# A change to a kernel

A Trainium2 kernel in raw Bass. Each change is traced through the code before it is run; then its result is given, and at the end why.

## The inputs

The reference program's inputs, by name, type and shape:

~~~text
x: float32 [4, 512, 128]
ctx_1024: float32 [4, 32, 128]
L0_xattn_Wq: float32 [128, 128]
L0_xattn_Wk: float32 [128, 128]
L0_xattn_Wv: float32 [128, 128]
L0_xattn_gru_wih: float32 [384, 128]
L0_xattn_gru_whh: float32 [384, 128]
L0_xattn_gru_bih: float32 [384]
L0_xattn_gru_bhh: float32 [384]
L0_xattn_slot_norm_w: float32 [128]
L0_xattn_input_norm_w: float32 [128]
L0_ffn_Wg: float32 [128, 8]
L0_ffn_W1: float32 [8, 128, 512]
L0_ffn_W2: float32 [8, 512, 128]
~~~

## The kernel

This version passes the check below. Parts that the changes do not touch are left out, as marked.

~~~python
import concourse.bass as bass
from concourse import mybir
from contextlib import ExitStack
def slot_attention_and_switch_ffn(
    nc: bass.Bass,
    x: bass.AP,
    ctx_in: bass.AP,
    Wq: bass.AP,
    Wk: bass.AP,
    Wv: bass.AP,
    wih: bass.AP,
    whh: bass.AP,
# ... lines 13 to 20 left out
):
# ... lines 22 to 27 left out
    P = 128
    B, N, D = x.shape
    M = ctx_in.shape[1]
    G3 = wih.shape[0]
    E = Wg.shape[1]
    H = W1.shape[2]
    CAP = N // E
    NG = 2
    BG = B // NG
    C = N // P
    CG = BG * C
    J = H // P
    NP = E // 2
# ... lines 41 to 47 stand in the diff
    HALVES = ITERS * NG
    EPS_RMS = 1e-6
    EPS_ATT = 1e-6
    EPS_LN = 1e-5
    SCALE = float(D) ** -0.5
    STEPS = NG * NP
    DROPPED = 1024.0
    ctx = ExitStack()
    with ctx:
        def sb(name, shape, dt=f32):
            return ctx.enter_context(nc.sbuf_tensor(name, shape, dt))
        def sem(name):
            return ctx.enter_context(nc.semaphore(name))
        def sems(name, n):
            return [sem(f"{name}{i}") for i in range(n)]
        x_tok = sb("x_tok", [P, B * C, D])
        xn_tok = sb("xn_tok", [P, B * C, D])
        xT = sb("xT", [P, B, N])
        h = sb("h", [P, B, N])
        h2 = sb("h2", [P, B, N])
        Wq_t = sb("Wq_t", [P, D])
        bias_rows = sb("bias_rows", [6, D])
        norm_rows = sb("norm_rows", [2, D])
        cols = sb("cols", [P, 8])
        half_b = sb("half_b", [P, 3])
        Wg_t = sb("Wg_t", [P, E])
        Wg_c = sb("Wg_c", [P, E])
        WkvT = sb("WkvT", [P, 2, D])
        wihT = sb("wihT", [P, G3])
        whhT = sb("whhT", [P, G3])
        PnT = sb("PnT", [P, B * M])
        kvT = sb("kvT", [P, 2, B * M])
        Msc = sb("Msc", [P, B * M])
        VW = [sb(f"VW{g}", [P, G3]) for g in range(NG)]
        W1_t = sb("W1_t", [P, E, H])
        W2_t = sb("W2_t", [P, E, J, D])
        ident = sb("ident", [P, P])
        ident_r = sb("ident_r", [P, P], f32r)
        center = sb("center", [P, P])
        mean_w = sb("mean_w", [P, M])
        fold = sb("fold", [P, P])
        tri = sb("tri", [P, P], bf16)
        ones_b = sb("ones_b", [P, P], bf16)
        slot_iota = sb("slot_iota", [P, N])
        pair_iota = sb("pair_iota", [P, NP])
        rev = sb("rev", [P, CG, E])
# ... lines 94 to 101 left out
        mse = [sb(f"mse{g}", [P, NB]) for g in range(NG)]
        rho = [sb(f"rho{g}", [P, NB]) for g in range(NG)]
        rhoT = [sb(f"rhoT{g}", [P, NH]) for g in range(NG)]
        sc = [sb(f"sc{g}", [P, NH]) for g in range(NG)]
        smax = [sb(f"smax{g}", [P, 1]) for g in range(NG)]
        nmax = [sb(f"nmax{g}", [P, 1]) for g in range(NG)]
        omax = [sb(f"omax{g}", [KG, 1]) for g in range(NG)]
        esum = [sb(f"esum{g}", [P, 1]) for g in range(NG)]
        einv = [sb(f"einv{g}", [P, 1]) for g in range(NG)]
# ... lines 111 to 113 left out
        attn = [sb(f"attn{g}", [P, NH]) for g in range(NG)]
        msT = attn
        r_b = sb("r_b", [P, B, N])
        z_b = sb("z_b", [P, B, N])
        q_b = sb("q_b", [P, B, N])
        n_b = sb("n_b", [P, B, N])
        d_b = sb("d_b", [P, B, N])
        wih_t = n_b[:, 0, 0:G3].rearrange("p (a d) -> p a d", d=D)
        whh_t = n_b[:, 1, 0:G3].rearrange("p (a d) -> p a d", d=D)
        Wk_t, Wv_t = n_b[:, 2, 0:D], n_b[:, 2, D:2 * D]
        ctx_t, ctx_n, ctx_sq = (n_b[:, 3, k * D:(k + 1) * D] for k in range(3))
        lg = sb("lg", [P, B * C, E])
        lmax = sb("lmax", [P, B * C])
        lex = sb("lex", [P, B * C, E])
        lsum = sb("lsum", [P, B * C])
        gate = sb("gate", [P, B * C])
        first = sb("first", [P, B * C, E])
        fmax = sb("fmax", [P, B * C])
        mask = sb("mask", [P, B * C, E], bf16)
        mpos = sb("mpos", [P, B * C, E])
        posr = sb("posr", [P, B * C])
        over = sb("over", [P, B * C])
        slot0 = sb("slot0", [P, B * C])
        slot = sb("slot", [P, B * C])
        slot_r = sb("slot_r", [P, B * C], f32r)
# ... lines 139 to 158 stand in the diff
        gate_bank = [ps[:, 2 * i:2 * i + 2, :] for i in range(BG)]
        RV = [a[:, :, 0:NH] for a in gate_bank]
        HV = [a[:, :, NH:N] for a in gate_bank]
        ZV = [ps[:, 2 * (BG + i):2 * (BG + i) + 2, 0:NH] for i in range(BG)]
        sc_ps, ms_ps = bank[4][:, NH:N], bank[5][:, NH:N]
        sum_ps, den_ps = bank[6][:, NH:NH + 1], bank[7][:, NH:N]
        acc_bank = [bank[4], bank[5]]
        back2_bank = [bank[4], bank[5], bank[0], bank[1]]
        choice_bank = [bank[6], bank[0]]
        row_bank = [bank[4], bank[5]]
        disp_bank = [bank[2], bank[3], bank[0], bank[1]]
        x_bank = [bank[6], bank[7]]
        norm_bank = [ps[:, 6, :], ps[:, 7, :], ps[:, 6, :], None]
        late_x_bank = [bank[1], bank[0]]
# ... lines 173 to 192 stand in the diff
        x2T, x2P, x2st, x2mv, x2rs, x2nm, x2ln, x2c, xhi, xlv = (
# ... lines 194 to 202 stand in the diff
        def halves(a):
            return a.rearrange("p (f n) -> p f n", f=2)
        @block.sync
        def _(sp):
            def load_x(b):
                sp.dma_start(x_tok[:, b * C:(b + 1) * C, :],
                             x[b].rearrange("(c p) d -> p c d", p=P)).then_inc(x_in[b], 16)
# ... lines 210 to 213 left out
            sp.dma_start(bias_rows[0:3, :], bih.rearrange("(a d) -> a d", d=D)).then_inc(bias_in, 16)
            sp.dma_start(bias_rows[3:6, :], bhh.rearrange("(a d) -> a d", d=D)).then_inc(bias_in, 16)
# ... lines 216 to 222 left out
            for k in range(NP):
# ... lines 224 to 226 left out
            for b in range(B - 1):
                sp.wait_ge(fin, C * (b + 1))
                sp.dma_start(out[b].rearrange("(c p) d -> p c d", p=P),
                             res[:, b, :].rearrange("p (c d) -> p c d", d=D)).then_inc(out_done, 16)
            for k in range(2):
                cs = slice(2 * k, 2 * k + 2)
                sp.wait_ge(fin, C * (B - 1) + 2 * k + 2)
                sp.dma_start(out[B - 1].rearrange("(c p) d -> p c d", p=P)[:, cs, :],
                             res[:, B - 1, :].rearrange("p (c d) -> p c d", d=D)[:, cs, :]).then_inc(out_done, 16)
            sp.wait_ge(out_done, 16 * (B + 1))
        @block.gpsimd
        def _(pool):
            nc.gpsimd.memset(ident[:, :], 0.0).then_inc(pool_set, 1)
            nc.gpsimd.memset(tri[:, :], 1.0).then_inc(pool_set, 1)
            pool.wait_ge(pool_set, 2)
            nc.gpsimd.affine_select(out=ident[:, :], in_=ident[:, :], compare_op=ALU.not_equal, fill=1.0,
# ... lines 243 to 245 left out
            nc.gpsimd.iota(slot_iota[:, :], [[1, N]], base=0, channel_multiplier=0,
                           allow_small_or_imprecise_dtypes=True).then_inc(pool_set, 1)
            nc.gpsimd.iota(pair_iota[:, :], [[P, NP]], base=0, channel_multiplier=1,
                           allow_small_or_imprecise_dtypes=True).then_inc(pool_set, 1)
            nc.gpsimd.iota(rev[:, :, :], [[0, CG], [-1, E]], base=E, channel_multiplier=0,
                           allow_small_or_imprecise_dtypes=True).then_inc(pool_set, 1)
            pool.wait_ge(pool_set, 4)
            for k in range(2):
                nc.gpsimd.tensor_copy(fold[:, k * KG:(k + 1) * KG], ident[:, 0:KG]).then_inc(fold_set, 1)
            pool.wait_ge(fold_set, 2)
            for k in range(2):
                nc.gpsimd.tensor_tensor(fold[:, k * KG:(k + 1) * KG], fold[:, k * KG:(k + 1) * KG],
                                        ident[:, KG:P], ALU.add).then_inc(fold_set, 1)
            pool.wait_ge(dve_set, 3)
            pool.wait_ge(cssq, 1)
            nc.gpsimd.tensor_scalar(rho_c[:, :], ssq[:, :], 1.0 / D, EPS_RMS, ALU.mult, ALU.add).then_inc(crho, 1)
            pool.wait_ge(crho, 1)
            nc.gpsimd.tensor_tensor(rho_c[:, :], rho_c[:, :], mhalf[:, 0:1], ALU.pow).then_inc(crho, 1)
            def x_rstd(b):
                cs = slice(b * C, (b + 1) * C)
# ... lines 266 to 271 left out
            def rho_step(g, t):
                s = S[g]
                pool.wait_ge(s["msT"], t + 1)
                nc.gpsimd.tensor_scalar(mse[g][:, :], msT[g][:, :].rearrange("p (j q) -> p j q", q=SQ)[:, :, 0],
                                        1.0, EPS_RMS, ALU.mult, ALU.add).then_inc(s["mse"], 1)
                pool.wait_ge(s["mse"], t + 1)
                nc.gpsimd.tensor_tensor(rho[g][:, :], mse[g][:, :], mhalf[:, 0:NB], ALU.pow).then_inc(s["rho"], 1)
            def x2_rstd(b):
                cs = slice(b * C, (b + 1) * C)
# ... lines 281 to 285 left out
            rho_step(0, 0)
            x_rstd(3)
            for half in range(HALVES - 1):
                ot, og = divmod(half + 1, NG)
                rho_step(og, ot)
            for b in range(B):
                x2_rstd(b)
# ... lines 293 to 302 stand in the diff
            fetch_rows(0)
            fetch_rows(1)
        @block.scalar
        def _(act):
            act.dma_start(ctx_t[:, :], ctx_in.rearrange("b m d -> (b m) d")).then_inc(ctx_in_s, 16)
            act.dma_start(norm_rows[0:1, :], slot_w.rearrange("(a d) -> a d", d=D)).then_inc(norms_in, 16)
            act.dma_start(norm_rows[1:2, :], input_w.rearrange("(a d) -> a d", d=D)).then_inc(norms_in, 16)
# ... lines 310 to 312 left out
            nc.scalar.activation(ident_r[:, :], ident[:, :], ACT.Copy)
            def x_out(b):
                act.wait_ge(xTp, b + 1)
                nc.scalar.activation(xT[:, b, :], (x_bank[b] if b < 2 else late_x_bank[b - 2])[:, :],
                                     ACT.Copy).then_inc(xTc, 1)
# ... lines 318 to 320 left out
            nc.scalar.activation(WkvT[:, :, :], bank[0][:, 0:2 * P].rearrange("p (a d) -> p a d", d=D),
                                 ACT.Copy).then_inc(wtr_c, 1)
            act.wait_ge(wtr, 4)
            nc.scalar.activation(whhT[:, 0:2 * D], bank[1][:, 0:2 * D], ACT.Copy, scale=0.5)
            nc.scalar.activation(whhT[:, 2 * D:G3], bank[1][:, 2 * D:G3], ACT.Copy, scale=0.25).then_inc(wtr_c, 1)
            nc.scalar.activation(cols[:, 0:6], bank[1][:, G3:G3 + 6], ACT.Copy).then_inc(wtr_c, 1)
            act.wait_ge(kv_p, 1)
            nc.scalar.activation(kvT[:, :, :], bank[0][:, 0:2 * B * M].rearrange("p (a m) -> p a m", a=2),
                                 ACT.Copy).then_inc(kv_c, 1)
            def square(g, i, t):
                s, b = S[g], batch(g, i)
                act.wait_ge(s["h_ready"], BG * t + i + 1)
                nc.scalar.activation(h2[:, b, :], h[:, b, :], ACT.Square, scale=0.5).then_inc(s["sq"], 1)
            def first_slots(b):
                act.wait_ge(xnT, b + 1)
                if b < 3:
                    nc.scalar.activation(h[:, b, :], norm_bank[b], ACT.Copy, scale=2.0).then_inc(S[b // BG]["h_ready"], 1)
                else:
                    nc.scalar.activation(halves(h[:, b, :]), ZV[0], ACT.Copy, scale=2.0).then_inc(S[b // BG]["h_ready"], 1)
            def vw_out(g):
                act.wait_ge(vw_p, g + 1)
                nc.scalar.activation(VW[g][:, :], vw_bank[g][:, 0:G3], ACT.Copy).then_inc(vw_c, 1)
            def wih_out():
                act.wait_ge(wtr, 5)
                nc.scalar.activation(wihT[:, :], bank[2][:, 0:G3], ACT.Copy).then_inc(wtr_c, 1)
            def exps(g, t):
                s = S[g]
                act.wait_ge(s["nmax"], t + 1)
                nc.scalar.activation(ex[g][:, :], sc[g][:, :], ACT.Exp, bias=nmax[g][:, 0:1],
                                     accum_out=esum[g][:, 0:1]).then_inc(s["exp"], 1)
            def reset(g, i, t):
                s, b, k = S[g], batch(g, i), BG * t + i + 1
                act.wait_ge(s["rh"], k)
                nc.scalar.activation(halves(r_b[:, b, :]), RV[i], ACT.Tanh, bias=half_b[:, 0:1],
                                     scale=0.5).then_inc(s["tr"], 1)
            def bias_n(g, i, t):
                s, k = S[g], BG * t + i + 1
                act.wait_ge(s["hn"], k)
                nc.scalar.activation(HV[i], HV[i], ACT.Identity, bias=half_b[:, 2:3]).then_inc(s["hb"], 1)
# ... lines 360 to 365 stand in the diff
                s, b, k = S[g], batch(g, i), BG * t + i + 1
                act.wait_ge(s["xn"], k)
                nc.scalar.activation(halves(n_b[:, b, :]), HV[i], ACT.Tanh, bias=cols[:, 2:3]).then_inc(s["n"], 1)
            def x2_out(b):
                cs = slice(b * C, (b + 1) * C)
                act.wait_ge(x2P, b + 1)
                nc.scalar.activation(x2_tok[:, cs, :], back2_bank[b][:, :].rearrange("p (c d) -> p c d", d=D),
                                     ACT.Copy).then_inc(x2c, 1)
# ... lines 374 to 378 left out
            def x_high(b):
                cs = slice(b * C, (b + 1) * C)
                act.wait_ge(x2ln, (b + 1) * C)
                nc.scalar.activation(x_hi[:, cs, :], xln[:, cs, :], ACT.Copy).then_inc(xhi, 1)
            def gate_exp(g):
                cs = slice(g * CG, (g + 1) * CG)
                act.wait_ge(gl, g + 1)
                nc.scalar.activation(lex[:, cs, :], lg[:, cs, :], ACT.Exp).then_inc(lx, 1)
            def dispatched_out(b):
                act.wait_ge(xeP, b + 1)
                nc.scalar.activation(xe[:, :, b, :], disp_bank[b][:, :].rearrange("p (e c) -> p e c", c=CAP),
                                     ACT.Copy).then_inc(xeC, 1)
            def rows_out(b):
                act.wait_ge(srP, b - BG + 1)
                nc.scalar.activation(srow[:, b, :], row_bank[b % BG][:, :], ACT.Copy).then_inc(srC, 1)
# ... lines 394 to 396 left out
            wih_out()
            first_slots(0)
            square(0, 0, 0)
            first_slots(1)
            square(0, 1, 0)
            vw_out(0)
            vw_out(1)
# ... lines 404 to 411 stand in the diff
            for half in range(HALVES - 1):
                t, g = divmod(half, NG)
                ot, og = divmod(half + 1, NG)
                reset(g, 0, t)
                reset(g, 1, t)
                update(g, 1, t)
                update(g, 0, t)
                candidate(g, 0, t)
                candidate(g, 1, t)
                exps(og, ot)
# ... lines 422 to 445 left out
            def gelu(s):
                if s == 1:
                    act.wait_ge(x2T, B)
                if s >= 2:
                    act.wait_ge(yP, s - 1)
                for e in range(2):
                    act.wait_ge(hidP, 2 * s + e + 1)
                    nc.scalar.activation(hid[s % 2][:, e, :, :],
                                         hid_bank[e][:, :].rearrange("p (j s) -> p j s", j=J),
                                         ACT.Gelu_apprx_tanh).then_inc(hidC, 1)
            def y_out(s):
                act.wait_ge(yP, s + 1)
# ... lines 458 to 474 stand in the diff
            gelu(1)
            y_out(0)
            x2_norm(2)
            gelu(2)
            x_high(2)
            x2_norm(3)
            x_high(3)
# ... lines 482 to 485 left out
            dispatched_out(2)
            dispatched_out(3)
            rows_out(2)
            rows_out(3)
            gelu(4)
            for s in range(NP, STEPS):
                if s + 1 < STEPS:
# ... lines 493 to 501 stand in the diff
            v.memset(mean_w[:, :], 1.0 / D).then_inc(dve_set, 1)
            v.memset(ones_b[:, :], 1.0).then_inc(dve_set, 1)
            v.memset(mhalf[:, :], -0.5).then_inc(dve_set, 1)
            dve.wait_ge(pool_set, 4)
            v.tensor_scalar(center[:, :], ident[:, :], -1.0 / D, None, ALU.add).then_inc(dve_set, 1)
            dve.wait_ge(ctx_in_s, 16)
            v.tensor_tensor_reduce(out=ctx_sq[:, :], in0=ctx_t[:, :], in1=ctx_t[:, :], scale=1.0, scalar=0.0,
# ... lines 509 to 516 left out
            def x_norm(b):
                dve.wait_ge(xrstd, 2 * b + 2)
                for c in range(b * C, (b + 1) * C):
                    v.tensor_scalar(xn_tok[:, c, :], x_tok[:, c, :], mv[:, c, 0:1], rstd[:, c:c + 1],
                                    ALU.subtract, ALU.mult).then_inc(xnorm, 1)
# ... lines 522 to 525 left out
            v.tensor_copy(cols[:, 6:8], bank[1][:, 0:2]).then_inc(m_c, 1)
# ... lines 527 to 529 left out
            v.tensor_scalar(PnT[:, :], bank[3][:, 0:P], cols[:, 7:8], None, ALU.mult).then_inc(m_c, 1)
# ... lines 531 to 533 left out
            v.tensor_scalar(Msc[:, :], bank[3][:, 0:B * M], cols[:, 6:7], 0.5 * SCALE, ALU.mult, ALU.mult).then_inc(m_c, 1)
            v.tensor_copy(Wg_c[:, :], bank[3][:, 256:256 + E]).then_inc(m_c, 1)
            def squares(g, t):
                dve.wait_ge(S[g]["ms"], t + 1)
                v.transpose(msT[g][:, :], ms_ps).then_inc(S[g]["msT"], 1)
            def spread_rho(g, t):
                s = S[g]
                dve.wait_ge(s["rho"], t + 1)
                v.transpose(rhoT[g][:, :].rearrange("p (j q) -> p j q", q=SQ),
                            rho[g][:, :].unsqueeze(2).broadcast_to([P, NB, SQ])).then_inc(s["rhoT"], 1)
# ... lines 544 to 549 stand in the diff
                    dve.wait_ge(S[1]["tz"], BG * t)
                v.tensor_tensor_reduce(out=sc[g][:, :], in0=sc_ps, in1=rhoT[g][:, :], scale=1.0,
                                       scalar=-3.0e38, op0=ALU.mult, op1=ALU.max,
                                       accum_out=smax[g][:, 0:1]).then_inc(s["smax"], 1)
            def maxima(g, t):
                s = S[g]
                dve.wait_ge(s["smax"], t + 1)
                v.tensor_scalar(omax[g][:, :], smax[g][KG:P, :], -1.0, None, ALU.mult).then_inc(s["omax"], 1)
                dve.wait_ge(s["omax"], t + 1)
                v.scalar_tensor_tensor(out=nmax[g][0:KG, :], in0=smax[g][0:KG, :], scalar=-1.0, in1=omax[g][:, :],
                                       op0=ALU.mult, op1=ALU.min).then_inc(s["fmx"], 1)
                dve.wait_ge(s["fmx"], t + 1)
                v.tensor_copy(nmax[g][KG:P, :], nmax[g][0:KG, :]).then_inc(s["nmax"], 1)
            def softmax_scale(g, t):
                s = S[g]
                dve.wait_ge(s["fold"], t + 1)
                v.reciprocal(einv[g][:, :], sum_ps).then_inc(s["einv"], 1)
            def inv_denominators(g, t):
                s = S[g]
                dve.wait_ge(s["den"], t + 1)
                v.transpose(msT[g][:, :], den_ps).then_inc(s["denT"], 1)
                dve.wait_ge(s["denT"], t + 1)
                v.tensor_scalar(denc[g][:, :], msT[g][:, :].rearrange("p (j q) -> p j q", q=SQ)[:, :, 0],
# ... lines 573 to 575 left out
            def spread_inv(g, t):
                s = S[g]
                dve.wait_ge(s["deni"], t + 1)
                v.transpose(rhoT[g][:, :].rearrange("p (j q) -> p j q", q=SQ),
                            deni[g][:, :].unsqueeze(2).broadcast_to([P, NB, SQ])).then_inc(s["rdT"], 1)
            def attention(g, t):
                s = S[g]
                dve.wait_ge(s["rdT"], t + 1)
                v.scalar_tensor_tensor(out=attn[g][:, :], in0=ex[g][:, :], scalar=einv[g][:, 0:1],
                                       in1=rhoT[g][:, :], op0=ALU.mult, op1=ALU.mult).then_inc(s["attn"], 1)
            def reset_hn(g, i, t):
                s, b, k = S[g], batch(g, i), BG * t + i + 1
                dve.wait_ge(s["tr"], k)
# ... lines 589 to 591 left out
            def kept_slots(g, i, t):
                s, b, k = S[g], batch(g, i), BG * t + i + 1
                dve.wait_ge(s["tz"], BG * t + BG - i)
                v.scalar_tensor_tensor(out=d_b[:, b, :], in0=z_b[:, b, :], scalar=1.0, in1=h[:, b, :],
# ... lines 596 to 602 left out
            def new_slots(g, i, t):
# ... lines 604 to 606 left out
                v.scalar_tensor_tensor(out=h[:, b, :], in0=d_b[:, b, :], scalar=0.5, in1=n_b[:, b, :],
                                       op0=ALU.mult, op1=ALU.subtract).then_inc(s["h_ready"], 1)
            def final_x(b):
                g, i = b // BG, b % BG
                dve.wait_ge(xTc, b + 1)
                dve.wait_ge(S[g]["h_ready"], BG * ITERS + i + 1)
# ... lines 613 to 627 left out
            def x2_shift(b):
                cs = slice(b * C, (b + 1) * C)
# ... lines 630 to 632 left out
            def x_low(b):
                cs = slice(b * C, (b + 1) * C)
                dve.wait_ge(xhi, b + 1)
                v.tensor_tensor(x_lo[:, cs, :], xln[:, cs, :], x_hi[:, cs, :].bitcast(f32),
                                ALU.subtract).then_inc(xlv, 1)
            def wide(a, cs):
                return a[:, cs].unsqueeze(2).broadcast_to([P, cs.stop - cs.start, E])
            def choices(g):
                return choice_bank[g][:, 0:CG * E].rearrange("p (c e) -> p c e", e=E)
            def choose(g):
                cs = slice(g * CG, (g + 1) * CG)
# ... lines 644 to 646 left out
                v.tensor_tensor(lg[:, cs, :], choices(g), wide(lmax, cs), ALU.subtract).then_inc(dl, 1)
# ... lines 648 to 654 left out
            def place(g):
                cs = slice(g * CG, (g + 1) * CG)
# ... lines 657 to 661 left out
                v.tensor_scalar(over[:, cs], posr[:, cs], float(CAP), DROPPED, ALU.is_ge, ALU.mult).then_inc(pl, 1)
                v.scalar_tensor_tensor(out=slot0[:, cs], in0=fmax[:, cs], scalar=-float(CAP), in1=posr[:, cs],
                                       op0=ALU.mult, op1=ALU.add).then_inc(pl, 1)
                dve.wait_ge(pl, 6 * g + 4)
                v.scalar_tensor_tensor(out=slot[:, cs], in0=slot0[:, cs], scalar=float(CAP * E), in1=over[:, cs],
# ... lines 667 to 669 left out
            def dispatch_hot(b):
                if b >= 2:
                    dve.wait_ge(xeP, b - 1)
                for c in range(C):
                    v.tensor_scalar(disp[:, b % 2, c, :], slot_iota[:, :], slot[:, b * C + c:b * C + c + 1], None,
                                    ALU.is_equal).then_inc(dsp, 1)
            def scale_logits(g):
                cs = slice(g * CG, (g + 1) * CG)
                dve.wait_ge(x2rs, 2 * BG * (g + 1))
                v.tensor_tensor(lg[:, cs, :], lg[:, cs, :], wide(rstd, cs), ALU.mult).then_inc(gl, 1)
            def gates(g):
                cs = slice(g * CG, (g + 1) * CG)
# ... lines 682 to 699 left out
            for half in range(HALVES - 1):
                t, g = divmod(half, NG)
                ot, og = divmod(half + 1, NG)
# ... lines 703 to 740 left out
            final_x(2)
            new_slots(g, 1, t)
            final_x(3)
            gates(0)
            def combine_hot(s):
                g, k = divmod(s, NP)
                if k >= 2:
# ... lines 748 to 778 stand in the diff
            source_rows(1)
            x2_stats(2)
            x2_stats(3)
            choose(1)
            x2_shift(2)
            x2_shift(3)
            place(1)
            dispatch_hot(2)
            x_low(2)
            dispatch_hot(3)
            x_low(3)
# ... lines 790 to 804 stand in the diff
            gated_out(3)
        @block.tensor
        def _(pe):
            mm = nc.tensor.matmul
            tr = nc.tensor.transpose
            def keep_clock(n, to=2):
                for _ in range(n):
                    mm(bank[to][:, 0:N], ones_b[:, :], ones_b[:, 0:1].broadcast_to([P, N]), start=True, stop=True)
# ... lines 813 to 815 left out
            def x_T(b):
# ... lines 817 to 819 left out
                to = x_bank[b] if b < 2 else late_x_bank[b - 2]
                for c in range(C):
                    last = tr(to[:, c * P:(c + 1) * P], x_tok[:, b * C + c, :], ident[:, :])
                last.then_inc(xTp, 1)
            def norm_T(b):
                if b < 2:
                    pe.wait_ge(xTc, b + 1)
                if b == 2:
                    pe.wait_ge(S[0]["h_ready"], 1)
                if b == 3:
                    pe.wait_ge(S[0]["smax"], 1)
                pe.wait_ge(xnorm, (b + 1) * C)
                for c in range(C):
                    to = norm_bank[b][:, c * P:(c + 1) * P] if b < 3 else ZV[0][:, c // 2, c % 2 * P:(c % 2 + 1) * P]
                    last = tr(to, xn_tok[:, b * C + c, :], ident[:, :])
                last.then_inc(xnT, 1)
# ... lines 836 to 838 left out
            tr(bank[1][:, 0:2], norm_rows[:, :], ident[0:2, 0:2]).then_inc(wtr, 1)
            pe.wait_ge(cnorm, 1)
            tr(bank[3][:, 0:P], ctx_n[:, :], ident[:, :]).then_inc(wtr, 1)
# ... lines 842 to 844 left out
            tr(bank[0][:, 0:P], Wk_t[:, :], ident[:, :])
            tr(bank[0][:, P:2 * P], Wv_t[:, :], ident[:, :]).then_inc(wtr, 1)
# ... lines 847 to 849 left out
            for a in range(3):
                tr(bank[1][:, a * P:(a + 1) * P], whh_t[:, a, :], ident[:, :])
            tr(bank[1][:, G3:G3 + 6], bias_rows[:, :], ident[0:6, 0:6]).then_inc(wtr, 1)
# ... lines 853 to 855 left out
            mm(bank[0][:, 0:B * M], WkvT[:, 0, :], PnT[:, :], start=True, stop=True)
            mm(bank[0][:, B * M:2 * B * M], WkvT[:, 1, :], PnT[:, :], start=True, stop=True).then_inc(kv_p, 1)
            pe.wait_ge(wih_in, 16)
            for a in range(3):
                last = tr(bank[2][:, a * P:(a + 1) * P], wih_t[:, a, :], ident[:, :])
            last.then_inc(wtr, 1)
# ... lines 862 to 865 left out
            mm(bank[3][:, 0:B * M], Wq_t[:, :], kvT[:, 0, :], start=True, stop=True)
            mm(bank[3][:, 256:256 + E], center[:, :], Wg_t[:, :], start=True, stop=True).then_inc(m_p, 1)
            norm_T(0)
            def v_wih(g):
# ... lines 870 to 873 left out
                for hf, i in HS:
                    b, p = batch(g, i), hf * KG + i * M
                    last = mm(vw_bank[g][p:p + M, 0:G3], kvT[:, 1, b * M:(b + 1) * M], wihT[:, :],
                              start=True, stop=True)
                last.then_inc(vw_p, 1)
            def scores(g, t):
                s = S[g]
                pe.wait_ge(s["h_ready"], BG * (t + 1))
                if t == 0 and g == 1:
# ... lines 883 to 890 stand in the diff
                if t == 0 and g == 1:
                    pe.wait_ge(S[0]["msT"], 1)
                for hf, i in HS:
                    b, p = batch(g, i), hf * KG + i * M
                    last = mm(ms_ps[p:p + M, :], mean_w[:, :], h2[:, b, hf * NH:(hf + 1) * NH],
                              start=True, stop=True)
                last.then_inc(s["ms"], 1)
            def exp_sums(g, t):
                s = S[g]
# ... lines 900 to 906 stand in the diff
                pe.wait_ge(s["einv"], t + 1)
                for k in range(P // M):
                    rows = slice(k * M, (k + 1) * M)
                    last = mm(den_ps[rows, :], einv[g][rows, 0:1].broadcast_to([M, M]), ex[g][rows, :],
                              start=False, stop=True, skip_group_check=True)
                last.then_inc(s["den"], 1)
            def gate_free(g, i, t):
                if g == 1:
                    pe.wait_ge(S[0]["n"], BG * t + i + 1)
                elif t > 0:
                    pe.wait_ge(S[1]["n"], BG * (t - 1) + i + 1)
            def slots_r(g, i, t):
                s, b = S[g], batch(g, i)
                gate_free(g, i, t)
                pe.wait_ge(s["h_ready"], BG * t + i + 1)
                for hf in range(2):
                    mm(RV[i][:, hf, :], whhT[:, 0:P], h[:, b, hf * NH:(hf + 1) * NH], start=True, stop=False,
                       skip_group_check=True)
            def slots_n(g, i, t):
                s, b = S[g], batch(g, i)
                for hf in range(2):
                    last = mm(HV[i][:, hf, :], whhT[:, 2 * P:3 * P], h[:, b, hf * NH:(hf + 1) * NH], start=False,
                              stop=False, skip_group_check=True)
                last.then_inc(s["hn"], 1)
            def slots_z(g, i, t, parts=(0, 1)):
                s, b = S[g], batch(g, i)
                if i == 0:
                    if g == 0:
                        pe.wait_ge(S[1]["msT"], t + 1)
                    elif t + 1 < ITERS:
                        pe.wait_ge(S[0]["msT"], t + 2)
                elif g == 1:
                    pe.wait_ge(S[0]["tz"], BG * t + 1)
                elif t > 0:
                    pe.wait_ge(S[1]["tz"], BG * (t - 1) + 1)
                else:
                    pe.wait_ge(S[1]["h_ready"], 1)
                for hf in parts:
                    mm(ZV[i][:, hf, :], whhT[:, P:2 * P], h[:, b, hf * NH:(hf + 1) * NH], start=True, stop=False,
                       skip_group_check=True)
            def attn_gate(g, i, gate, to):
                b = batch(g, i)
                for hf in range(2):
                    p = hf * KG + i * M
                    last = mm(to[:, hf, :], VW[g][p:p + M, gate * P:(gate + 1) * P], attn[g][p:p + M, :],
                              start=False, stop=True, skip_group_check=True)
                return last
# ... lines 954 to 965 left out
            def x2_back(b):
# ... lines 967 to 969 left out
                for c in range(C):
                    last = tr(back2_bank[b][:, c * P:(c + 1) * P], xT[:, b, c * P:(c + 1) * P], ident[:, :])
                last.then_inc(x2P, 1)
            def logits(b):
# ... lines 974 to 978 left out
                for c in range(C):
                    last = mm(choice_bank[g][:, (i * C + c) * E:(i * C + c + 1) * E], xT[:, b, c * P:(c + 1) * P],
                              Wg_c[:, :], start=True, stop=True)
                last.then_inc(lgP, 1)
            def positions(g):
                pe.wait_ge(mk, g + 1)
                to = choice_bank[g][:, 0:CG * E].rearrange("p (b c) -> p b c", b=BG)
                of = mask[:, g * CG:(g + 1) * CG, :].rearrange("p (b c) e -> p b (c e)", b=BG)
                for k in range(1, C):
                    mm(to[:, :, k * E:C * E], ones_b[:, :], of[:, :, 0:(C - k) * E], start=(k == 1),
                       stop=False, skip_group_check=True)
                mm(to, tri[:, :], of, start=False, stop=True, skip_group_check=True).then_inc(posP, 1)
            def slot_rows(b):
# ... lines 992 to 994 left out
                for c in range(C):
                    last = mm(row_bank[b % BG][:, c * P:(c + 1) * P],
                              slot_r[:, b * C + c:b * C + c + 1].broadcast_to([P, P]),
                              ident_r[:, :], start=True, stop=True)
                last.then_inc(srP, 1)
            def dispatch(b):
# ... lines 1001 to 1004 left out
                for part in (x_hi, x_lo):
                    pe.wait_ge(xhi if part is x_hi else xlv, b + 1)
                    for c in range(C):
                        if part is x_hi:
                            pe.wait_ge(dsp, b * C + c + 1)
                        last = mm(disp_bank[b][:, :], part[:, b * C + c, :], disp[:, b % 2, c, :],
                                  start=(c == 0 and part is x_hi), stop=(c == C - 1 and part is x_lo))
                last.then_inc(xeP, 1)
            norm_T(1)
            v_wih(0)
            v_wih(1)
            pe.wait_ge(m_c, 3)
            scores(0, 0)
            mean_squares(0, 0)
            slots_r(0, 0, 0)
            slots_n(0, 0, 0)
            norm_T(2)
            pe.wait_ge(vw_c, NG)
# ... lines 1023 to 1034 stand in the diff
                ot, og = divmod(half + 1, NG)
# ... lines 1036 to 1041 stand in the diff
                slots_r(og, 1, ot)
                exp_sums(og, ot)
                slots_n(og, 0, ot)
                denominators(og, ot)
                slots_n(og, 1, ot)
                if t + 1 < ITERS:
                    scores(g, t + 1)
                    mean_squares(g, t + 1)
            t, g = ITERS - 1, NG - 1
            attn_r(g, t)
            slots_z(g, 0, t)
# ... lines 1053 to 1060 left out
            keep_clock(2, to=7)
            positions(0)
            keep_clock(12, to=7)
            dispatch(0)
            dispatch(1)
            def up(s):
                g, k = divmod(s, NP)
                for e in range(2):
                    ex_ = 2 * k + e
                    n = 2 * s + e
                    if n >= 2:
                        pe.wait_ge(hidC, n - 1)
                    rhs = xe[:, ex_, BG * g:BG * (g + 1), :].rearrange("p b c -> p (b c)")
                    for j in range(J):
                        last = mm(hid_bank[e][:, j * BG * CAP:(j + 1) * BG * CAP],
                                  W1_t[:, ex_, j * P:(j + 1) * P], rhs, start=True, stop=True)
                    last.then_inc(hidP, 1)
            def down(s):
                k = s % NP
                pe.wait_ge(hidC, 2 * (s + 1))
                if s >= NP + 2:
                    pe.wait_ge(yl, s - NP - 1)
                elif s >= 2:
                    pe.wait_ge(ysb, s - 1)
                for i in range(BG):
                    for j in range(J):
                        for e in range(2):
                            last = mm(y_bank[s % 2][e * CAP:(e + 1) * CAP, i * D:(i + 1) * D],
                                      hid[s % 2][:, e, j, i * CAP:(i + 1) * CAP], W2_t[:, 2 * k + e, j, :],
                                      start=(j == 0), stop=(j == J - 1))
                last.then_inc(yP, 1)
            def combine(s):
                g, k = divmod(s, NP)
# ... lines 1094 to 1111 stand in the diff
            pe.wait_ge(xeC, BG)
            up(0)
            x2_back(3)
            up(1)
            logits(2)
            logits(3)
            down(0)
            positions(1)
# ... lines 1120 to 1128 left out
            pe.wait_ge(xeC, B)
            up(4)
            up(5)
            down(4)
            up(6)
            down(5)
            combine(4)
            up(7)
            down(6)
            combine(5)
# ... lines 1139 to 1146 stand in the diff
def kernel(**inputs):
    import numpy as _np
    import concourse.bacc as _bacc
    from concourse import mybir as _mybir
    from concourse.bass_utils import run_bass_kernel_spmd as _run
    nc = _bacc.Bacc("TRN2", target_bir_lowering=False, num_devices=1)
    arrays, args = {}, []
    for name in _INS:
# ... lines 1155 to 1162 left out
~~~

## The check

Each version is built for the chip and then run in the instruction-level simulator with its race detector on. The run must end, and the outputs must be finite and agree with the reference within bounds. A version can fail by a data race, a semaphore race, a deadlock, NaN or inf, wrong values, a read of memory that it has not written, or a refusal by the build. The simulator fills memory that was never written with NaN and refuses most reads of bytes that still belong to an earlier tile.

## Change 1, to the kernel above

~~~diff
--- before.py
+++ after.py
@@ -41,7 +41,6 @@
     KG = BG * M
     NH = N // 2
     HS = [(hf, i) for hf in range(2) for i in range(BG)]
-    SLOT_HALF = [slice(0, NH), slice(NH, N)]
     SQ = 32
     NB = NH // SQ
     ITERS = 3
@@ -139,20 +138,18 @@
         x_hi = sb("x_hi", [P, B * C, D], f32r)
         x_lo = sb("x_lo", [P, B * C, D], f32r)
         disp = sb("disp", [P, 2, C, N], f32r)
-        comb = [sb(f"comb{k}", [P, B, N], f32r) for k in range(2)]
+        comb = [sb(f"comb{k}", [P, BG, N]) for k in range(2)]
         y_sb = sb("y_sb", [P, NP, BG, D])
         y_tok = sb("y_tok", [P, CG, D])
         row_of = sb("row_of", [P, CG], mybir.dt.uint32)
         y_rows = nc.dram_tensor("y_rows", [BG * E * CAP, D], f32)
-        y_hi = sb("y_hi", [P, 2, B, D], f32r)
-        y_lo = sb("y_lo", [P, 2, B, D], f32r)
+        y_late = sb("y_late", [P, 2, BG, D])
         x2_tok = xn_tok
         xln = x_tok
         srow = q_b
         hid = [a[:, 0:BG, :].rearrange("p b n -> p (b n)").rearrange("p (e j s) -> p e j s", e=2, j=J)
                for a in (r_b, z_b)]
         xe = h2[:, :, :].rearrange("p b n -> p (b n)").rearrange("p (e b c) -> p e b c", e=E, b=B)
-        oT = d_b
         res = h
         ps = ctx.enter_context(nc.psum_tensor("ps", [P, 8, N], f32))
         bank = [ps[:, i, :] for i in range(8)]
@@ -173,20 +170,19 @@
         vw_bank = [bank[2], bank[3]]
         hid_bank = [bank[2], bank[3]]
         y_bank = [bank[6], bank[7]]
-        back_bank = [[bank[2], bank[3]], [bank[0], bank[1]]]
         x_in = sems("x_in", B)
         ctx_in_s, wkv_in, wq_in, wih_in, whh_in = (sem(n) for n in ("ctx_ld", "wkv_ld", "wq_ld", "wih_ld", "whh_ld"))
         norms_in, bias_in, wg_in = sem("norms_ld"), sem("bias_ld"), sem("wg_ld")
         w1_in, w2_in = sem("w1_ld"), sem("w2_ld")
         out_done = sem("out_done")
         ysb, y_put, idx, y_zero = (sem(n) for n in ("ysb", "y_put", "idx", "y_zero"))
-        y_got = sems("y_got", BG)
+        y_got = sems("y_got", CG)
         pool_set, dve_set, fold_set = (sem(n) for n in ("pool_set", "dve_set", "fold_set"))
         xstat, xmv, xrstd, xnorm, xnT, hinit, xTp, xTc = (
             sem(n) for n in ("xstat", "xmv", "xrstd", "xnorm", "xnT", "hinit", "xTp", "xTc"))
         cssq, crho, cnorm, wtr, wtr_c, kv_p, kv_c, m_p, m_c, vw_p, vw_c, hb_set = (
             sem(n) for n in ("cssq", "crho", "cnorm", "wtr", "wtr_c", "kv_p", "kv_c", "m_p", "m_c", "vw_p", "vw_c", "hb_set"))
-        names = ["h_ready", "sq", "ms", "msT", "mse", "rho", "rhoT", "smax", "nmax", "exp", "einv",
+        names = ["h_ready", "sq", "scP", "ms", "msT", "mse", "rho", "rhoT", "smax", "nmax", "exp", "einv",
                  "den", "denT", "denc", "deni", "rdT", "attn", "omax", "fmx", "fold",
                  "rh", "xn", "zp", "tr", "hn", "hb", "q", "tz", "zh", "n", "c"]
         S = [{k: sem(f"{k}_{'AB'[g]}") for k in names} for g in range(NG)]
@@ -194,9 +190,9 @@
             sem(n) for n in ("x2T", "x2P", "x2st", "x2mv", "x2rs", "x2nm", "x2ln", "x2c", "xhi", "xlv"))
         lgP, lmx, dl, gl, lx, ls, gt, fi, fm, mk, posP, pl = (
             sem(n) for n in ("lgP", "lmx", "dl", "gl", "lx", "ls", "gt", "fi", "fm", "mk", "posP", "pl"))
-        dsp, xeP, xeC, srP, srC, cmb, hidP, hidC, yP, yh, yl, accP, accD, oTs, backP, fin = (
-            sem(n) for n in ("dsp", "xeP", "xeC", "srP", "srC", "cmb", "hidP", "hidC", "yP", "yh", "yl",
-                             "accP", "accD", "oTs", "backP", "fin"))
+        dsp, xeP, xeC, srP, srC, cmb, hidP, hidC, yP, yl, accP, accD, fin = (
+            sem(n) for n in ("dsp", "xeP", "xeC", "srP", "srC", "cmb", "hidP", "hidC", "yP", "yl",
+                             "accP", "accD", "fin"))
         block = ctx.enter_context(nc.Block())
         def batch(g, i):
             return BG * g + i
@@ -293,10 +289,12 @@
             nc.gpsimd.memset(y_tok[:, :, :], 0.0).then_inc(y_zero, 1)
             def fetch_rows(b):
                 for n in range(b * C, (b + 1) * C):
+                    if n >= 2:
+                        pool.wait_ge(y_got[n - 2], 16)
                     nc.gpsimd.indirect_dma_start(
                         out=y_tok[:, n, :], out_offset=None, in_=y_rows.ap(),
                         in_offset=bass.IndirectOffsetOnAxis(ap=row_of[:, n:n + 1], axis=0),
-                        bounds_check=BG * E * CAP - 1, oob_is_err=False).then_inc(y_got[b], 16)
+                        bounds_check=BG * E * CAP - 1, oob_is_err=False).then_inc(y_got[n], 16)
             pool.wait_ge(y_zero, 1)
             pool.wait_ge(idx, BG)
             pool.wait_ge(y_put, 16 * NP)
@@ -360,6 +358,8 @@
             def update(g, i, t):
                 s, b, k = S[g], batch(g, i), BG * t + BG - i
                 act.wait_ge(s["zp"], k)
+                if (g, i, t) == (0, 0, 0):
+                    act.wait_ge(S[1]["scP"], 1)
                 nc.scalar.activation(halves(z_b[:, b, :]), ZV[i], ACT.Tanh, bias=half_b[:, 1:2],
                                      scale=0.5).then_inc(s["tz"], 1)
             def candidate(g, i, t):
@@ -404,8 +404,8 @@
             act.wait_ge(hb_set, 3)
             bias_n(0, 0, 0)
             first_slots(2)
+            exps(0, 0)
             bias_n(0, 1, 0)
-            exps(0, 0)
             square(1, 0, 0)
             first_slots(3)
             square(1, 1, 0)
@@ -458,17 +458,13 @@
                 nc.scalar.activation(y_sb[:, s, :, :],
                                      y_bank[s % 2][:, 0:BG * D].rearrange("p (b d) -> p b d", d=D),
                                      ACT.Copy).then_inc(ysb, 1)
-            def y_high(s):
+            def y_late_out(s):
                 act.wait_ge(yP, s + 1)
                 if s >= NP + 2:
                     act.wait_ge(accP, s - NP - 1)
-                nc.scalar.activation(y_hi[:, s % 2, 0:BG, :],
+                nc.scalar.activation(y_late[:, s % 2, :, :],
                                      y_bank[s % 2][:, 0:BG * D].rearrange("p (b d) -> p b d", d=D),
-                                     ACT.Copy).then_inc(yh, 1)
-            def summed_out(b):
-                act.wait_ge(accD, b - BG + 1)
-                for cs in SLOT_HALF:
-                    nc.scalar.activation(oT[:, b, cs], acc_bank[b % BG][:, cs], ACT.Copy).then_inc(oTs, 1)
+                                     ACT.Copy).then_inc(yl, 1)
             x2_out(2)
             gelu(0)
             x2_out(3)
@@ -493,9 +489,7 @@
                     gelu(s + 1)
                 else:
                     gate_exp(1)
-                y_high(s)
-            summed_out(2)
-            summed_out(3)
+                y_late_out(s)
         @block.vector
         def _(dve):
             v = nc.vector
@@ -544,6 +538,7 @@
             def scaled_scores(g, t):
                 s = S[g]
                 dve.wait_ge(s["rhoT"], t + 1)
+                dve.wait_ge(s["scP"], t + 1)
                 if g == 1:
                     dve.wait_ge(S[0]["tz"], BG * (t + 1))
                 elif t > 0:
@@ -748,31 +743,24 @@
                     dve.wait_ge(accP, k - 1)
                 for b in range(BG * g, BG * (g + 1)):
                     dve.wait_ge(srC, b - BG + 1)
-                    v.tensor_scalar(comb[s % 2][:, b, :], srow[:, b, :], pair_iota[:, k:k + 1], None,
+                    v.tensor_scalar(comb[s % 2][:, b - BG, :], srow[:, b, :], pair_iota[:, k:k + 1], None,
                                     ALU.is_equal).then_inc(cmb, 1)
-            def y_low(s):
-                dve.wait_ge(yh, s - NP + 1)
-                if s >= NP + 2:
-                    dve.wait_ge(accP, s - NP - 1)
-                v.tensor_tensor(y_lo[:, s % 2, 0:BG, :],
-                                y_bank[s % 2][:, 0:BG * D].rearrange("p (b d) -> p b d", d=D),
-                                y_hi[:, s % 2, 0:BG, :].bitcast(f32), ALU.subtract).then_inc(yl, 1)
             def source_rows(i):
                 cs = slice(i * C, (i + 1) * C)
                 dve.wait_ge(pl, 5)
                 v.tensor_scalar(row_of[:, cs], slot[:, cs], float(i * E * CAP), None, ALU.add).then_inc(idx, 1)
             def gated_rows(b):
-                dve.wait_ge(y_got[b], 16 * C)
                 for n in range(b * C, (b + 1) * C):
                     c = n - b * C
+                    dve.wait_ge(y_got[n], 16)
                     v.scalar_tensor_tensor(out=res[:, b, c * D:(c + 1) * D], in0=y_tok[:, n, :],
                                            scalar=gate[:, n:n + 1], in1=x2_tok[:, n, :],
                                            op0=ALU.mult, op1=ALU.add).then_inc(fin, 1)
             def gated_out(b):
                 for c in range(C):
                     n = b * C + c
-                    dve.wait_ge(backP, 2 * ((n - BG * C) // 2) + 2)
-                    v.scalar_tensor_tensor(out=res[:, b, c * D:(c + 1) * D], in0=back_bank[b - BG][c // 2][:, c % 2 * D:(c % 2 + 1) * D],
+                    dve.wait_ge(accD, n - BG * C + 1)
+                    v.scalar_tensor_tensor(out=res[:, b, c * D:(c + 1) * D], in0=acc_bank[b - BG][:, c * D:(c + 1) * D],
                                            scalar=gate[:, n:n + 1], in1=x2_tok[:, n, :],
                                            op0=ALU.mult, op1=ALU.add).then_inc(fin, 1)
             source_rows(0)
@@ -790,15 +778,11 @@
             scale_logits(1)
             combine_hot(4)
             combine_hot(5)
-            y_low(4)
-            y_low(5)
             combine_hot(6)
             dve.wait_ge(gt, 1)
             gated_rows(0)
-            y_low(6)
             combine_hot(7)
             gated_rows(1)
-            y_low(7)
             gates(1)
             dve.wait_ge(gt, 2)
             gated_out(2)
@@ -883,8 +867,9 @@
                     pe.wait_ge(S[0]["smax"], 1)
                 for hf, i in HS:
                     b, p = batch(g, i), hf * KG + i * M
-                    mm(sc_ps[p:p + M, :], Msc[:, b * M:(b + 1) * M], h[:, b, hf * NH:(hf + 1) * NH],
-                       start=True, stop=True)
+                    last = mm(sc_ps[p:p + M, :], Msc[:, b * M:(b + 1) * M], h[:, b, hf * NH:(hf + 1) * NH],
+                              start=True, stop=True)
+                last.then_inc(s["scP"], 1)
             def mean_squares(g, t):
                 s = S[g]
                 pe.wait_ge(s["sq"], BG * (t + 1))
@@ -900,7 +885,7 @@
                 pe.wait_ge(s["exp"], t + 1)
                 if t == 0 and g == 0:
                     pe.wait_ge(S[1]["h_ready"], 1)
-                mm(sum_ps, fold[:, :], esum[g][:, 0:1], start=False, stop=True,
+                mm(sum_ps, fold[:, :], esum[g][:, 0:1], start=(g == 0 and t == 0), stop=True,
                    skip_group_check=True).then_inc(s["fold"], 1)
             def denominators(g, t):
                 s = S[g]
@@ -1023,12 +1008,11 @@
             slots_r(0, 1, 0)
             slots_n(0, 1, 0)
             pe.wait_ge(fold_set, 4)
+            slots_z(0, 1, 0, (1,))
+            exp_sums(0, 0)
+            norm_T(3)
+            denominators(0, 0)
             slots_z(0, 1, 0, (0,))
-            exp_sums(0, 0)
-            slots_z(0, 1, 0, (1,))
-            denominators(0, 0)
-            norm_T(3)
-            scores(1, 0)
             mean_squares(1, 0)
             for half in range(HALVES - 1):
                 t, g = divmod(half, NG)
@@ -1036,6 +1020,8 @@
                 attn_r(g, t)
                 slots_z(g, 0, t)
                 attn_z(g, t)
+                if half == 0:
+                    scores(1, 0)
                 attn_n(g, t)
                 slots_z(og, 1, ot)
                 slots_r(og, 0, ot)
@@ -1094,18 +1080,14 @@
                 pe.wait_ge(yl, k + 1)
                 for i in range(BG):
                     pe.wait_ge(cmb, BG * k + i + 1)
-                    for part in (y_hi, y_lo):
-                        last = mm(acc_bank[i][:, :], part[:, s % 2, i, :], comb[s % 2][:, BG * g + i, :],
-                                  start=(k == 0 and part is y_hi), stop=(k == NP - 1 and part is y_lo))
-                    if k == NP - 1:
-                        last.then_inc(accD, 1)
-                    elif i == BG - 1:
-                        last.then_inc(accP, 1)
-            def back(b):
-                for c in range(C):
-                    pe.wait_ge(oTs, 2 * (b - BG) + c // 2 + 1)
-                    to = back_bank[b - BG][c // 2][:, c % 2 * P:(c % 2 + 1) * P]
-                    tr(to, oT[:, b, c * P:(c + 1) * P], ident[:, :]).then_inc(backP, 1)
+                    for c in range(C):
+                        last = mm(acc_bank[i][:, c * D:(c + 1) * D], comb[s % 2][:, i, c * P:(c + 1) * P],
+                                  y_late[:, s % 2, i, :], start=(k == 0 and c == 0), stop=(k == NP - 1),
+                                  skip_group_check=True)
+                        if k == NP - 1:
+                            last.then_inc(accD, 1)
+                if k < NP - 1:
+                    last.then_inc(accP, 1)
             pe.wait_ge(w1_in, 16)
             pe.wait_ge(w2_in, 16)
             x2_back(2)
@@ -1139,8 +1121,6 @@
             down(7)
             combine(6)
             combine(7)
-            back(2)
-            back(3)
 _INS = ["x", "ctx_1024", "L0_xattn_Wq", "L0_xattn_Wk", "L0_xattn_Wv", "L0_xattn_gru_wih", "L0_xattn_gru_whh",
         "L0_xattn_gru_bih", "L0_xattn_gru_bhh", "L0_xattn_slot_norm_w", "L0_xattn_input_norm_w",
         "L0_ffn_Wg", "L0_ffn_W1", "L0_ffn_W2"]
~~~

### Trace

**Step 1. The hunks in order.**
- Constants: `SLOT_HALF` is removed.
- Buffers: `comb` becomes two [P, BG, N] f32 tiles (was B, f32r). `y_hi`/`y_lo` are replaced by `y_late` [P, 2, BG, D] f32. The alias `oT` is removed.
- `back_bank` is removed. `y_got` becomes CG=8 semaphores. `scP` is added per group. `yh`, `oTs` and `backP` are removed.
- Pool: `fetch_rows` waits on `y_got[n-2]` and increments `y_got[n]`.
- ACT: `update` gains a wait on `S[1]["scP"]` for (0,0,0). `exps(0,0)` moves before `bias_n(0,1,0)`. `y_late_out` replaces `y_high`, and `summed_out` is removed.
- DVE: `scaled_scores` waits on `scP`. `combine_hot` indexes `b - BG`. `y_low` is removed. `gated_rows` waits per row. `gated_out` reads `acc_bank` after `accD`.
- PE: `scores` increments `scP`. The `exp_sums` start flag becomes true for (0,0). The prologue is reordered and `scores(1,0)` moves into half 0. `combine` is transposed, and `back` is removed.

**Step 2. Sizes.** `fold` from `KG:P` and `ident[:, 0:KG]` gives KG=64, so BG=2, M=32, B=4. `C = N // P` with one bank per `bank[i]` gives N=512, C=4, NH=256, CG=8. The transposes give D=128. `combine_hot` for g=1 has b=2,3, so `b - BG`=0,1 fits. Calls with s<NP would go negative, but the printed calls are 4..7. Space shrinks.

**Step 3. Combine arithmetic.** out[token, d] = sum over pair rows of comb[pair row, token]·y[pair row, d]. lhsT is `comb[s % 2][:, i, c*P:(c+1)*P]`, [128,128], and rhs is `y_late[:, s % 2, i, :]`, [128,128]. The output is [128 tokens, D] at columns c*D of `acc_bank[i]`. `gated_out` reads the same columns as token block c of batch b. Both operands are f32, so dtypes agree, and the low part is no longer needed.

**Step 4. Start flags in combine.** For k=0, c=0 has start=True and clears the whole bank's bits. Columns c=1..3 find clear bits and overwrite. For k=1..3 all add. Bank 4 is i=0 and bank 5 is i=1, each with its own start. This is the idiom the Trainium skill's PSUM page allows: first_mm only on the first matmul in the bank, with disjoint columns. The stop flag lies on each final matmul and the group check is skipped. The result is sound.

**Step 5. accP and accD counts.** For k=0..2 one `accP` follows all matmuls, reaching 3. For k=3 `accD` rises by one per c, i=0 first: 1..4, then 5..8. `gated_out(2)` has n=8..11 and waits 1..4; `gated_out(3)` waits 5..8. Those order the data.

Does DVE read bank 4 while PE writes it? After accD=1, DVE reads `acc_bank[0]` columns 0:128 while the matmuls for c=1..3 write columns 128:512 of the same bank and all quadrants. The Trainium skill's PSUM page says a TensorE write and a VectorE read of one bank and quadrant collide even at disjoint columns. So what delays DVE? Before `gated_out(2)` DVE runs `gates(1)` and `dve.wait_ge(gt, 2)`. `gates(1)` depends on `gate_exp(1)`, which ACT issues before `y_late_out(7)`: in the loop at s=7 the `else` branch runs `gate_exp(1)` and then `y_late_out(s)`. So DVE may be at `accD` before `combine(7)` starts. `combine(7)` needs `yl` 4, from `y_late_out(7)`. Nothing printed makes DVE wait for accD=4 before reading column block 0.

**Step 6. Did the old form avoid this?** Old `back` used `2 * ((n - BG * C) // 2) + 2`, so the wait covered both transposes of a bank half: banks 2,3,0,1 each held two column blocks, and DVE read only after both had finished. That rounding existed precisely to keep PE and DVE off one bank. In the new form the four blocks c=0..3 share bank 4, and waiting `accD >= 1` leaves three writes unordered. The first read covers bank 4, columns 0:128, against the matmul at c=1 on bank 4, columns 128:256. The byte ranges are disjoint, so a byte-exact detector would see none, while a detector keeping to banks reports it.

**Step 7. y_late hazards.** `y_late_out(6)` overwrites slot 0, last read by `combine(4)`. It waits `accP >= 6-4-1 = 1`, set after combine(4)'s last matmul. s=7 waits 2. `combine_hot(6)` waits `accP >= k-1 = 1`, then k=3 waits 2, and both cover comb reuse. `down(6)` waits `yl >= 1` for bank 6, and `down(7)` waits 2. `y_late_out` is the only reader of `y_bank` now, so the count fits. `combine(s)` waits `yl >= k+1` before its reads.

**Step 8. Fetches.** `fetch_rows(0)` and `fetch_rows(1)`: n=2 waits `y_got[0]`, n=3 waits `y_got[1]`, up to n=7 waiting `y_got[5]`. Each is incremented once by 16. `gated_rows` waits on `y_got[n]`. No cycle appears and each semaphore has one increment.

**Step 9. Prologue on PE.** The order is `slots_z(0,1,0,(1,))`, `exp_sums(0,0)`, `norm_T(3)`, `denominators(0,0)`, `slots_z(0,1,0,(0,))`. `ZV[1]` is banks 6,7, columns 0:256: part 1 is bank 7, part 0 bank 6. `sum_ps` is bank 6, column 256. `exp_sums` now starts with start=True and clears bank 6's bits; `slots_z` part 0 later starts again on bank 6, with its data overwritten by itself. `sum_ps` keeps its data, since only bits clear. `den_ps` is bank 7 columns 256:512 with start=False, after part 1 cleared bank 7's bits, so it overwrites. `norm_T(3)` writes `ZV[0]`, banks 4,5 columns 0:256, with `S[0]["smax"]` waited.

Does `slots_z` part 0 on bank 6 meet DVE's read of `sum_ps`? `denominators` waits `einv`, so that read has finished. Does part 1 on bank 7 meet ACT's `first_slots` for `norm_bank[1]`? `slots_z(0,1,0)` waits `S[1]["h_ready"] >= 1`, which is `first_slots(2)`, later on ACT. `exp_sums` needs `exp` 1 from `exps(0,0)`, after `first_slots(2)`, whose input `norm_T(2)` is earlier on PE. No cycle.

**Step 10. `scores(1,0)` in half 0.** It writes `sc_ps`, bank 4 columns 256:512, with start=True after `slots_z(0,0,0)` and `attn_z(0,0)`. It clears bank 4's bits, but `attn_z` into `ZV[0]` has finished accumulating. ACT's `update(0,0,0)` reads banks 4,5, and waits `scP` 1, which closes the bank 4 conflict. `scores` waits `S[1]["h_ready"] >= 2`, from `first_slots(3)`, which ACT issues before the loop. `mean_squares(1,0)` writes bank 5 before `slots_z(0,0,0)`, and `slots_z` waits `S[1]["msT"] >= 1`, so DVE's read is over. DVE's `scaled_scores(1,0)` waits `tz` 2, which follows ACT's `update`, which follows `scP`; no cycle is seen in the printed lines. DVE's loop order is left out.

**Step 11. Weighing.** The prologue, counts, accumulation and buffer reuse hold. The place left open is `gated_out`: `dve.wait_ge(accD, n - BG * C + 1)` admits a VectorE read of bank 4 while `combine(7)` still writes its columns 128:512. DVE's path there has no other wait covering those matmuls, and f32 matmuls are long enough for overlap. The forecast is a PSUM bank conflict between PE and DVE, reported as a race. The remaining doubt is whether a check by exact bytes lets disjoint columns pass.

Verdict before the run: it fails with a data race (chance of passing: 22 in 100).

### Result

The version failed with a data race.

~~~text
PsumBankConflict: PSUM bank conflict (core 0): DVE READ(ps) and the earlier PE WRITE(ps) both use PSUM bank 4, partitions 0-31, and nothing orders them: the earlier instruction is PE instruction #601 and engine DVE is only synchronized with PE instructions through #598.
Prior Instruction I-1873 :  PE Matmult out=[dt.float32@ps_set+2432:[[4096, 128], [1, 128]]] in=[dt.float32@y_late_set+256:[[512, 128], [1, 128]], dt.float32@comb1_set+384:[[1024, 128], [1, 128]]] start_tensor_calc=False stop_tensor_calc=True tile_size=(128, 128) tile_position=(0, 0)  update:S[accD]++1
Current Instruction I-1057 : DVE TensorScalarPtr wait:S[accD]>=1 out=[dt.float32@h_set+1024:[[2048, 128], [1, 128]]] in=[dt.float32@ps_set+2048:[[4096, 128], [1, 128]], dt.float32@gate_set+8:[[16, 128], [1, 1]], dt.float32@xn_tok_set+1024:[[2048, 128], [1, 128]]] op0=AluOpType.mult reverse0=False op1=AluOpType.add reverse1=False apply_transpose=False is_tensor_scalar_addr=False is_scalar_tensor_tensor=True is_tensor_tensor_scan=False negate_second_output=False  update:S[fin]++1
~~~

## Trying a fix

Step 5 found it: `accD>=1` covers PE #598 (c=0), while #601 is c=3, writing ps+2432 as DVE reads ps+2048 in bank 4. `gated_out` must wait for all C increments of its bank; for b=3 the same line slips on bank 5.

~~~diff
--- before.py
+++ after.py
@@ -760,5 +760,5 @@
                 for c in range(C):
                     n = b * C + c
-                    dve.wait_ge(accD, n - BG * C + 1)
+                    dve.wait_ge(accD, C * (b - BG + 1))
                     v.scalar_tensor_tensor(out=res[:, b, c * D:(c + 1) * D], in0=acc_bank[b - BG][:, c * D:(c + 1) * D],
                                            scalar=gate[:, n:n + 1], in1=x2_tok[:, n, :],
~~~

The waits become 4 for `gated_out(2)` and 8 for `gated_out(3)`. `combine(7)` writes bank 4 for increments 1 to 4 and bank 5 for 5 to 8, so each read follows its bank's last write. The total stays 8, and nothing on PE waits for `fin`, so no deadlock arises. The remaining risk is another fault in the reordered prologue or wrong values hidden by the first stop; the printed waits and start flags there seem sound. Chance of passing: 88 in 100.

The patched version passed the check.

The run confirms that waits of 4 and 8 order `gated_out` behind the writes to its bank, and no other fault showed; the patched version was not run on a chip. The patch cures the fault. It gives up only the reads of a bank before that bank's last write, and keeps the overlap of `gated_out(2)` with the writes to bank 5. One `accD` per batch, with a wait of `b - BG + 1`, would serve as well.

## Why change 1 failed

The deciding rule comes from the Trainium skill's PSUM page: a TensorE write and a VectorE read of one bank and quadrant have to be ordered, at disjoint columns too. Before the change, `summed_out` waited for one `accD` per batch, and the rounded `backP` wait covered both transposes into a bank. By that page an overlap on a chip raises `PSUM_COLLISION` and can corrupt the read, so a chip is exposed too (not run).

The trace in hindsight. Steps 5 and 6 decided it. The message settles the doubt about a byte-exact detector: the check goes by bank and partitions.

Two steps hold a false sentence. Step 6 says that "Old `back` used `2 * ((n - BG * C) // 2) + 2`", but that wait on `backP` stood in `gated_out` on DVE; `back` on PE made the increments. Step 7 says "`y_late_out` is the only reader of `y_bank` now", but `y_out` also reads `y_bank[s % 2]`. `down(s)` for s from 2 to 5 is covered by `ysb >= s - 1`.

Step 5 rested on the left-out body of `gates` for its dependence on `gate_exp(1)`. Step 10 rested on the left-out `attn_z` as well as on the DVE loop order, and named only the second as left out. Step 11's "long enough for overlap" was a guess, and the check needs only the missing order. The trace named no second fault, and the patched version showed none.

To carry over. When a reader starts on per-slice increments instead of one at the end, check which later slices a producer on another engine writes in the same PSUM bank and quadrants. Each of those writes must be ordered before or after the read, even where the columns are disjoint; here the wait covers the last of them.
